# A change to a kernel

A Trainium2 kernel in raw Bass. Each change is traced through the code before it is run; then its result is given, and at the end why.

## The inputs

From the reference program:

~~~python
kernel_name = 'mk_flamingo_gated_d2_seqx_r8_d9e3c0'
~~~

The reference program's inputs, by name, type and shape:

~~~text
x: float32 [4, 256, 128]
ctx_1024: float32 [4, 256, 128]
g_xattn: float32 [2]
g_ffn: float32 [2]
L0_xattn_W_q: float32 [128, 128]
L0_xattn_W_k: float32 [128, 128]
L0_xattn_W_v: float32 [128, 128]
L0_xattn_b_v: float32 [128]
L0_xattn_W_o: float32 [128, 128]
L0_xattn_b_o: float32 [128]
L0_ffn_A: float32 [6, 100, 16]
L0_ffn_B: float32 [6, 16, 128]
L0_ffn_w_gate: float32 [128, 6]
L0_ffn_wt_w: float32 [128, 128]
L0_ffn_wt_b: float32 [128]
L0_ffn_wd_w: float32 [128, 128]
L0_ffn_wd_b: float32 [128]
L0_ffn_scale: float32 [1]
L1_xattn_Wq: float32 [128, 512]
L1_xattn_Wk: float32 [128, 512]
L1_xattn_Wv: float32 [128, 512]
L1_xattn_Wo: float32 [512, 128]
L1_xattn_bo: float32 [128]
L1_ffn_W1: float32 [8, 128, 512]
L1_ffn_b1: float32 [8, 512]
L1_ffn_W2: float32 [8, 512, 128]
L1_ffn_b2: float32 [8, 128]
L1_ffn_Wr: float32 [128, 8]
L1_ffn_br: float32 [8]
L1_ffn_gamma: float32 [128]
L1_ffn_beta: float32 [128]
~~~

## The kernel

This version passes the check below. Parts that the changes do not touch are left out, as marked.

~~~python
from contextlib import ExitStack
import concourse.bass as bass
from concourse import mybir
B, S, D = 4, 256, 128
P = 128
NT = B * S // P
H0, D0 = 16, 8
NX, NL, NR = 6, 100, 16
EL, ELT = 120, 5
D1 = 64
# ... lines 11 to 19 stand in the diff
V_G, V_BO0, V_BO1, V_WDB, V_GAM, V_BET, V_BR, V_SC = 0, 4, 132, 260, 388, 516, 644, 652
NVEC = 653
C_ID, C_MASK, C_L0, C_W6, C_IOTA = 0, 128, 384, 389, 395
NCONST = 403
M0 = -6
# ... lines 25 to 27 left out
STEPS = range(M0, M1 + 2 * B + 2)
ON_PE = ("mT", "oT", "wo0", "xT", "gate", "q", "wo1", "r1", "r2", "r3", "base")
def events(g, late):
# ... lines 31 to 62 left out
        put(M1 + 2.5 + 2 * b, "fin", b)
        put(M1 + 3.5 + 2 * b, "out", b)
# ... lines 65 to 77 stand in the diff
        uses += [ev for late in (0, 1) for ev in events(g, late) if ev[0] in ON_PE]
    return uses
def build_program(nc, x, ctxT, w0, wo0, ab, wtd, wgate, vecs, cols, w1, wo1, wr, b12, w12, consts,
                  out, qk_scr):
# ... lines 82 to 84 left out
    AXX = mybir.AxisListType.X
# ... lines 86 to 89 left out
    with ctx:
        def sb(name, shape, dt=fp32):
            return ctx.enter_context(nc.sbuf_tensor(name, shape, dt))
        def sem(name):
            return ctx.enter_context(nc.semaphore(name))
        W0 = sb("W0", [P, 3, P])
        WO0 = sb("WO0", [P, P])
        AB = sb("AB", [NR, NX * (NL + P)])
        WTD = sb("WTD", [P, 2, P])
        TG = sb("TG", [P, 606])
        VEC = sb("VEC", [P, NVEC])
        COL = sb("COL", [P, 2])
        W1 = sb("W1", [P, 3, F])
# ... lines 103 to 107 left out
        IDB = sb("IDB", [P, P], bf16)
        MSKB = sb("MSKB", [P, 2, P], bf16)
# ... lines 110 to 112 left out
        X = sb("X", [P, NT, D])
        XH = sb("XH", [P, NT, D])
        XT = sb("XT", [P, B * S])
        CT = sb("CT", [P, B * S])
        ST = sb("ST", [P, NT, 6])
# ... lines 118 to 128 stand in the diff
        VAF = VA[:, :, :, :].rearrange("p a b c -> p (a b c)")
# ... lines 130 to 137 stand in the diff
        OD = sb("OD", [P, 2, 2, P])
        ODT = sb("ODT", [P, 2, S])
        VT = sb("VT", [P, NX * NL])
        VP = sb("VP", [EL, ELT, P])
# ... lines 142 to 146 left out
        TE = BIGF[:, 8192:9992].rearrange("p (a n) -> p a n", a=3)
        SM0 = sb("SM0", [P, NT])
        RM0 = sb("RM0", [P, NT])
        PTE = VAF[0:EL, 2048:3328].rearrange("p (a t n) -> p a t n", a=2, t=ELT)
        DL = BIGF[:, 10240:10752].rearrange("p (a n) -> p a n", a=2)
        WS = BIGF[:, 10752:11008]
        CE = VAF[:, 3328:3584]
        ZE = VAF[:, 3584:3840]
# ... lines 155 to 163 stand in the diff
        PT1 = BIGF[:, 3072:6144].rearrange("p (a h j i) -> p a h j i", a=3, h=2, j=2)
        W12 = BIGF[:, 6144:14336].rearrange("p (m n) -> p m n", m=8)
        HT = BIGF[:, 14336:16384].rearrange("p (a f s) -> p a f s", a=2, f=FT)
# ... lines 167 to 188 left out
        PS = ctx.enter_context(nc.psum_tensor("PS", [P, 8, 512], fp32))
        PSF = PS[:, :, :].rearrange("p k n -> p (k n)")
# ... lines 191 to 199 stand in the diff
        s_mv, s_rstd, s_xh, s_xt = map(sem, ("s_mv", "s_rstd", "s_xh", "s_xt"))
# ... lines 201 to 207 stand in the diff
        s_s0, s_mx0, s_mparts, s_mt = map(sem, ("s_s0", "s_mx0", "s_mparts", "s_mt"))
        s_tok, s_tokc, s_vt, s_vtc, s_vp, s_vpc = map(sem, ("s_tok", "s_tokc", "s_vt", "s_vtc", "s_vp", "s_vpc"))
        s_rc1, s_p1p = sem("s_rc1"), sem("s_p1p")
        s_k1, s_k1c = sem("s_k1"), sem("s_k1c")
        s_sta, s_stb, s_pa, s_p0, s_pm, s_av0, s_ots, s_ott, s_od, s_odt = map(
            sem, ("s_sta", "s_stb", "s_pa", "s_p0", "s_pm", "s_av0", "s_ots", "s_ott", "s_od", "s_odt"))
        s_lg, s_te, s_pe, s_pte, s_ptec, s_acc, s_dl = map(
            sem, ("s_lg", "s_te", "s_pe", "s_pte", "s_ptec", "s_acc", "s_dl"))
        s_ce, s_cg, s_ln, s_ws = map(sem, ("s_ce", "s_cg", "s_ln", "s_ws"))
        s_s1, s_nm1, s_e1, s_p1, s_t1, s_pt1a, s_pt1d, s_av1, s_ot1 = map(
            sem, ("s_s1", "s_nm1", "s_e1", "s_p1", "s_t1", "s_pt1a", "s_pt1d", "s_av1", "s_ot1"))
        s_q1, s_lgr, s_er, s_idx, s_dd, s_e2, s_oh, s_oht, s_b1s = map(
            sem, ("s_q1", "s_lgr", "s_er", "s_idx", "s_dd", "s_e2", "s_oh", "s_oht", "s_b1s"))
        d_w12 = [sem(f"d_w12_{b}") for b in range(B)]
        s_h, s_g, s_y, s_yc, s_fin, d_out = map(sem, ("s_h", "s_g", "s_y", "s_yc", "s_fin", "d_out"))
        c_dve, c_pool = sem("c_dve"), sem("c_pool")
        def chain(eng, s):
            count = [0]
            def link(ins):
                count[0] += 1
                ins.then_inc(s, 1)
                eng.wait_ge(s, count[0])
            return link
        block = ctx.enter_context(nc.Block())
# ... lines 232 to 286 stand in the diff
                    e = sp.value_load(IDX[0:1, b, k:k + 1], min_val=0, max_val=NE - 1)
                    sp.dma_start(W12[:, 2 * b + k, :],
                                 w12[bass.ds(e, 1)].rearrange("o p n -> (o p) n")).then_inc(d_w12[b], 16)
            for b in range(B):
                sp.wait_ge(s_fin, b + 1)
                sp.dma_start(out[b * S:(b + 1) * S].rearrange("(t p) d -> p t d", p=P),
                             X[:, 2 * b:2 * b + 2, :]).then_inc(d_out, 16)
            sp.wait_ge(d_out, 16 * B)
        @block.gpsimd
        def _(pool):
            link = chain(pool, c_pool)
# ... lines 298 to 306 stand in the diff
                link(g_.tensor_scalar_add(VE[:, 2 * b:2 * b + 2], MV[:, 2 * b:2 * b + 2, 1], EPS_LN))
                g_.tensor_tensor(RS[:, 2 * b:2 * b + 2], VE[:, 2 * b:2 * b + 2], HALF[:, :],
                                 ALU.pow).then_inc(s_rstd, 1)
            def add_bias(n, off):
                b = n % B
# ... lines 312 to 324 stand in the diff
                g_.tensor_tensor(VEC[:, off:off + D], VEC[:, off:off + D],
                                 TG4[:, gate:gate + 1].to_broadcast([P, D]), ALU.mult)
            link(g_.tensor_tensor(GT[:, :], VEC[:, V_GAM:V_GAM + D],
                                  TG4[:, 3:4].to_broadcast([P, D]), ALU.mult))
            pool.wait_ge(s_xh, B)
            for b in range(B):
                add_bias(b, V_BO0)
            def mask0(n):
                pool.wait_ge(s_p0, n + 1)
                pt = PT0[:, n % 3]
# ... lines 335 to 344 left out
            for g in STEPS:
                if 0 <= g < 4 * B:
                    mask0(g)
                if g == E0 + 5:
                    pool.wait_ge(s_av0, 4 * B)
                    g_.memset(VAF[:, 0:2048], 0.0).then_inc(s_qz, 1)
                if 1 <= g - A1 < 4 * B + 1:
                    normalise1(g - A1 - 1)
                for ev in events(g, 0) + events(g, 1):
# ... lines 354 to 356 left out
                    if kind == "exp0":
                        pool.wait_ge(s_ce, b + 1)
                        link(g_.tensor_scalar(ZE[:, :], CE[:, :], 0.0, EPS_LOG, ALU.is_equal, ALU.mult))
                        g_.tensor_tensor(CE[:, :], CE[:, :], ZE[:, :], ALU.add).then_inc(s_cg, 1)
# ... lines 361 to 371 left out
                    if kind == "fin":
                        rstd(4 * B + b)
# ... lines 374 to 388 stand in the diff
            a.activation(IDB[:, :], ident, ACT.Copy)
            a.activation(MSKB[:, :, :], CST[:, C_MASK:C_MASK + 2 * P].rearrange("p (a b) -> p a b", a=2),
                         ACT.Copy).then_inc(s_cst, 1)
            def project(b):
                copy_xT(0, b)
                act.wait_ge(s_qk, b + 1)
                a.activation(SPLIT[b][:, 0:7:6], banks(4 + b % 2).rearrange("p (a t) -> p a t", a=2),
                             ACT.Copy).then_inc(s_hi, 1)
                act.wait_ge(s_v0p, b + 1)
                a.activation(VA[:, 2 * b:2 * b + 2, :, 0:8],
                             banks(6, 256).rearrange("p (t h d) -> p t h d", t=2, h=H0),
                             ACT.Copy).then_inc(s_v0, 1)
            def expert_tokens(t):
                if t == 0:
                    act.wait_ge(s_tok, 1)
                    a.activation(TG[:, 0:300], banks(2, 300), ACT.Copy)
                    a.activation(TG[:, 306:606], banks(3, 300), ACT.Copy).then_inc(s_tokc, 1)
# ... lines 406 to 423 stand in the diff
                src = banks(KV_BANK[m])
                if j < 2:
                    dst = KT1[:, 2 * j:2 * j + 2, b * S:(b + 1) * S]
# ... lines 427 to 447 stand in the diff
                             ACT.Copy).then_inc(s_ptec, 1)
            def exps_te(n):
                act.wait_ge(s_te, n + 1)
                a.activation(TE[:, n % 3, :], TE[:, n % 3, :], ACT.Exp, scale=D ** -0.5,
                             accum_out=SM0[:, n:n + 1]).then_inc(s_pe, 1)
            def exps1(n):
                act.wait_ge(s_nm1, n + 1)
                for h in range(2):
                    for it in range(2):
                        last = a.activation(PR[:, n % 3, h, it, :],
                                            banks(2 * (n % 2) + h)[:, it * S:(it + 1) * S], ACT.Exp,
                                            scale=D1 ** -0.5, bias=NM1[:, n % 2, 2 * h + it:2 * h + it + 1],
                                            accum_out=SM1[:, n % 2, 2 * h + it:2 * h + it + 1])
                last.then_inc(s_e1, 1)
            def probs1(n):
                act.wait_ge(s_t1, n + 1)
                a.activation(PT1[:, n % 3, 1].rearrange("p j i -> p (j i)"), banks(5),
                             ACT.Copy).then_inc(s_pt1a, 1)
            def outs1(p):
                act.wait_ge(s_av1, 2 * p + 2)
                a.activation(OT1[:, (p // 2) % 2, 2 * (p % 2):2 * (p % 2) + 2, :],
                             banks(6).rearrange("p (c t) -> p c t", c=2), ACT.Copy).then_inc(s_ot1, 1)
            def gelu(m):
# ... lines 471 to 474 left out
                for f in range(FT):
                    last = a.activation(HT[:, m % 2, f, :], banks(2 * (m % 2), 1024)[:, f * S:(f + 1) * S],
                                        ACT.Gelu, bias=B1S[:, m // 2, f, m % 2:m % 2 + 1])
                last.then_inc(s_g, 1)
            def event(ev):
                kind, b = ev[0], ev[-1]
# ... lines 481 to 487 stand in the diff
                    a.activation(ODT[:, b % 2, :], misc[:, 0:S], ACT.Identity, bias=COL[:, 0:1]).then_inc(s_odt, 1)
                if kind == "xT":
                    copy_xT(ev[1], b)
                if kind == "exp0":
# ... lines 492 to 494 left out
                    a.activation(CE[:, :], DL[:, b % 2, :], ACT.Exp, scale=VEC[:, V_SC:V_SC + 1]).then_inc(s_ce, 1)
# ... lines 496 to 500 left out
                if kind == "q":
# ... lines 502 to 505 left out
                    for h in range(2):
                        rows = slice(64 * h, 64 * h + 64)
# ... lines 508 to 510 left out
                if kind == "r1b":
                    act.wait_ge(s_lgr, b + 1)
                    a.activation(ER[:, b, :], LG[:, b, :], ACT.Exp, bias=MR[:, b:b + 1],
                                 accum_out=SR[:, b:b + 1]).then_inc(s_er, 1)
                if kind == "r1c":
                    act.wait_ge(s_dd, b + 1)
                    a.activation(E2[:, b:b + 1], DD[:, b:b + 1], ACT.Exp).then_inc(s_e2, 1)
# ... lines 518 to 527 stand in the diff
                    exps_te(g - E0 - 1)
                if E0 + 2 <= g < E0 + 2 + NT:
# ... lines 530 to 542 left out
        def _(dve):
            v = nc.vector
            link = chain(dve, c_dve)
# ... lines 546 to 555 left out
            def x_tiles(b):
                return b, (X[:, 2 * b, :], X[:, 2 * b + 1, :])
            def apply_norm(layer, b):
                dve.wait_ge(s_rstd, B * layer + b + 1)
                for t in (2 * b, 2 * b + 1):
# ... lines 561 to 572 stand in the diff
                ps = banks(4 + b % 2).rearrange("p (a t) -> p a t", a=2)
# ... lines 574 to 600 stand in the diff
                z = banks(6).rearrange("p (i h c) -> p i h c", i=2, h=8)
                link(v.reciprocal(RC0[:, :, :], z[:, :, :, 8]))
                v.tensor_tensor(OD[:, b % 2, :, 64 * half:64 * half + 64].rearrange("p i (h d) -> p i h d", h=8),
                                z[:, :, :, 0:8], RC0[:, :, :].unsqueeze(3).to_broadcast([P, 2, 8, 8]),
                                ALU.mult).then_inc(s_od, 1)
            def add_wo(use, b, gate, off, nbias):
# ... lines 607 to 609 left out
                ins = v.scalar_tensor_tensor(xs, misc[:, off:off + S], TG4[:, gate:gate + 1], xs, ALU.mult, ALU.add)
# ... lines 611 to 613 left out
            def prepare_te(n):
# ... lines 615 to 622 left out
                v.tensor_tensor(TE[:, n % 3, :].rearrange("p (a e l) -> p a e l", a=2, e=3), lg,
                                SH6[:, k, :].rearrange("p (a e) -> p a e", a=2).unsqueeze(3).to_broadcast(
                                    [P, 2, 3, NL]), ALU.subtract).then_inc(s_te, 1)
            def finish_te(n):
# ... lines 627 to 633 left out
                v.scalar_tensor_tensor(dl, acc[:, 0:D], RM0[:, n:n + 1], dl, ALU.mult, ALU.add).then_inc(s_dl, 1)
# ... lines 635 to 640 left out
            def normalise1(n):
# ... lines 642 to 645 left out
                for it in range(2):
                    pr = PR[:, n % 3, 0, it, :]
                    last = v.tensor_scalar(pr, pr, RC1[:, k, it:it + 1], None, ALU.mult)
# ... lines 649 to 651 left out
                v.tensor_copy(PT1[:, n % 3, 0].rearrange("p j i -> p (j i)"), banks(4)).then_inc(s_pt1d, 1)
            def event(ev):
# ... lines 654 to 663 stand in the diff
                    add_wo("wo1", b, 1, 0, B + b + 1)
# ... lines 665 to 691 left out
                if kind == "r1b":
# ... lines 693 to 696 left out
                    v.tensor_tensor(DD[:, b:b + 1], TOP[:, b, 1:2], TOP[:, b, 0:1], ALU.subtract).then_inc(s_dd, 1)
# ... lines 698 to 730 left out
                if kind == "fin":
                    stats((b, (yb[:, 0:D], yb[:, D:2 * D])))
                    dve.wait_ge(s_mv, 4 * B + b + 1)
                    for t in range(2):
                        yt = yb[:, t * D:(t + 1) * D]
                        v.scalar_tensor_tensor(yt, yt, MV[:, 2 * b + t, 0:1], GT[:, :], ALU.subtract,
                                               ALU.mult).then_inc(s_yg, 1)
                if kind == "out":
                    dve.wait_ge(s_rstd, 4 * B + b + 1)
                    dve.wait_ge(s_yg, 2 * b + 2)
                    dve.wait_ge(s_xbo, 2 * B + b + 1)
                    for t in range(2):
                        last = v.scalar_tensor_tensor(xs[:, t, :], yb[:, t * D:(t + 1) * D],
                                                      RS[:, 2 * b + t:2 * b + t + 1], xs[:, t, :], ALU.mult, ALU.add)
# ... lines 745 to 755 stand in the diff
                    finish_te(g - E0 - 4)
# ... lines 757 to 773 left out
        def _(pe):
            mm = nc.tensor.matmul
# ... lines 776 to 802 left out
            def project(b):
                transpose_x(0, b)
                cols = slice(b * S, (b + 1) * S)
                if b == 0:
                    pe.wait_ge(d_w0, 16)
                if b % 2 == 0:
                    pe.wait_ge(d_ctx[b // 2], 16)
                if b >= 2:
                    pe.wait_ge(s_parts, b - 1)
                bank = banks(4 + b % 2)
                mm(bank[:, S:2 * S], W0[:, 1, :], CT[:, cols], start=True, stop=True)
                pe.wait_ge(s_xt, b + 1)
                mm(bank[:, 0:S], W0[:, 0, :], XT[:, cols], start=True, stop=True).then_inc(s_qk, 1)
                if b >= 1:
                    pe.wait_ge(s_v0, b)
                for t in range(2):
                    last = mm(banks(6)[:, t * P:(t + 1) * P], CT[:, b * S + t * P:b * S + (t + 1) * P],
                              W0[:, 2, :], start=True, stop=True)
                last.then_inc(s_v0p, 1)
            def expert_tokens(t):
                if t == 0:
                    pe.wait_ge(d_ab, 48)
                    for e in range(NX):
                        last = mm(banks(2 + e // 3)[:, (e % 3) * NL:(e % 3 + 1) * NL],
                                  AB[:, NX * NL + e * P:NX * NL + (e + 1) * P], AB[:, e * NL:(e + 1) * NL],
                                  start=True, stop=True)
                    last.then_inc(s_tok, 1)
# ... lines 830 to 836 stand in the diff
                    pe.wait_ge(s_vtc, 1)
                    for i in range(ELT):
                        last = mm(banks(2, 640)[0:EL, i * P:(i + 1) * P], VT[:, i * EL:(i + 1) * EL], WTD[:, 1, :],
# ... lines 840 to 863 stand in the diff
                                  CT[:, b * S:(b + 1) * S], start=True, stop=True)
                else:
# ... lines 866 to 935 stand in the diff
                pe.wait_ge(s_ots, pp + 1)
                if pp >= 1:
                    pe.wait_ge(s_od, pp)
                for it in range(2):
                    for q in range(2):
                        last = nc.tensor.transpose(banks(6)[:, (2 * it + q) * P:(2 * it + q + 1) * P],
                                                   OTS[:, pp % 2, q * S + it * P:q * S + (it + 1) * P], ident)
                last.then_inc(s_ott, 1)
            def logits(n):
                if n == 0:
                    pe.wait_ge(s_p0, 4 * B)
                    pe.wait_ge(s_k1c, 4 * B)
# ... lines 948 to 952 left out
                mm(banks(2 * (n % 2) + 1, 300), xt, TG[:, 306:606], start=True, stop=True).then_inc(s_lg, 1)
            def transpose_te(n):
                pe.wait_ge(s_pe, n + 1)
                if n == 0:
                    pe.wait_ge(s_ots, 2 * B)
# ... lines 958 to 1003 left out
            def outputs1(n):
# ... lines 1005 to 1011 left out
                for jt in range(2):
                    for h in range(2):
                        rows = slice(64 * h, 64 * h + 64)
# ... lines 1015 to 1044 left out
            def event(ev):
# ... lines 1046 to 1050 left out
                if kind == "mT":
                    pe.wait_ge(s_mparts, b + 1)
# ... lines 1053 to 1059 stand in the diff
                        last = nc.tensor.transpose(misc[:, it * P:(it + 1) * P], OD[:, b % 2, it, :], ident)
                elif kind == "wo0":
                    pe.wait_ge(s_odt, b + 1)
                    if b == 0:
                        pe.wait_ge(d_late, 64)
                    for it in range(2):
                        last = mm(misc[:, S + it * P:S + (it + 1) * P], ODT[:, b % 2, it * P:(it + 1) * P],
                                  WO0[:, :], start=True, stop=True)
# ... lines 1068 to 1091 left out
                elif kind == "r3":
                    pe.wait_ge(s_oht, b + 1)
                    for f in range(FT):
                        last = mm(misc[:, 2 * f:2 * f + 2], B12[:, f * P:(f + 1) * P], OHT[:, b, 0:2, 0],
                                  start=True, stop=True)
                elif kind == "base":
                    pe.wait_ge(s_oht, b + 1)
                    for t in range(2):
                        last = mm(misc[:, t * P:(t + 1) * P], OHT[:, b, 2, :], B12[:, F:F + P], start=True, stop=True)
# ... lines 1101 to 1111 stand in the diff
                    scores1(n)
                if M1 <= g < M1 + 2 * B:
                    hidden(g - M1)
# ... lines 1115 to 1128 stand in the diff
                    transpose_te(g - E0 - 2)
                if E0 + 3 <= g < E0 + 3 + NT:
# ... lines 1131 to 1140 left out
def kernel(**inputs):
# ... lines 1142 to 1146 left out
    fp = np.float32
    c = np.zeros((P, NCONST), fp)
    c[:, C_ID:C_ID + P] = np.eye(P, dtype=fp)
    row, col = np.mgrid[0:P, 0:P]
    for it in range(2):
        keep = (col < row) | ((row == 0) & (col == 0) & (it == 0))
        c[:, C_MASK + it * P:C_MASK + (it + 1) * P] = np.where(keep, fp(0), fp(-BIG))
    flat = np.arange(EL)[:, None] + EL * np.arange(ELT)[None, :]
# ... lines 1155 to 1161 stand in the diff
        "w0": np.stack([by_feature(i["L0_xattn_W_q"]), by_feature(i["L0_xattn_W_k"]), i["L0_xattn_W_v"]], 1),
        "wo0": i["L0_xattn_W_o"],
        "ab": cat([i["L0_ffn_A"].transpose(2, 0, 1).reshape(NR, NX * NL),
                   i["L0_ffn_B"].transpose(1, 0, 2).reshape(NR, NX * D)], 1),
        "wtd": np.stack([i["L0_ffn_wt_w"].T, i["L0_ffn_wd_w"].T], 1),
        "wgate": i["L0_ffn_w_gate"],
        "vecs": cat([np.stack([i["g_xattn"], i["g_ffn"]], 0).reshape(4)[[0, 1, 2, 3]], i["L0_xattn_b_o"],
# ... lines 1169 to 1186 left out
    args.append(nc.dram_tensor("qk_scr", (B, 2, 6, P, S), mybir.dt.bfloat16, kind="Internal").ap())
# ... lines 1188 to 1190 left out
~~~

## The check

Each version is built for the chip and then run in the instruction-level simulator with its race detector on. The run must end, and the outputs must be finite and agree with the reference within bounds. A version can fail by a data race, a semaphore race, a deadlock, NaN or inf, wrong values, a read of memory that it has not written, or a refusal by the build. The simulator fills memory that was never written with NaN and refuses most reads of bytes that still belong to an earlier tile.

## Change 1, to the kernel above

~~~diff
--- before.py
+++ after.py
@@ -11,9 +11,11 @@
 NE, F = 8, 512
 FT = F // P
 KR = 6 * D0
-KV_LATE = 4 * B - 9
-KV_BANK = [6] * 3 + [4, 5, 6] * 2 + [m % 2 for m in range(KV_LATE)]
-KZ = 96
+KS = KR + 2
+KV_FIRST = 8
+KV_BANK = [m % 2 for m in range(KV_FIRST)] + [6, 4, 5, 6, 4, 5, 6, 4]
+UNITS = ((1, 0), (1, 1), (0, 0), (1, 2), (1, 3), (0, 1))
+NU = len(UNITS)
 BIG = 1.0e30
 EPS_LN = 1e-5
 EPS_LOG = 1.1920928955078125e-07
@@ -65,13 +67,19 @@
     return at
 def kvs(g):
     t = g - M0
-    if t < 3:
-        return [t]
+    if t < 4:
+        return [KV_FIRST + t]
     if t < 6:
-        return [2 * t - 3, 2 * t - 2]
-    if 4 * B <= t < 4 * B + KV_LATE:
-        return [t - KV_LATE]
+        return [KV_FIRST + 2 * t - 4, KV_FIRST + 2 * t - 3]
     return []
+def units(g):
+    t = g - M0
+    if t >= 4 * B:
+        return []
+    n = NU * (t // 4) + (0, 1, 3, 4)[t % 4]
+    return [n, n + 1] if t % 2 else [n]
+PROLOGUE = (("project", 0), ("project", 1), ("kv", 0), ("tokens", 0), ("kv", 1), ("project", 2), ("kv", 2),
+            ("tokens", 1), ("kv", 3), ("project", 3), ("kv", 4), ("tokens", 2), ("kv", 5), ("kv", 6), ("kv", 7))
 def misc_uses():
     uses = [("xT", 0, b) for b in range(B)]
     for g in STEPS:
@@ -118,11 +126,13 @@
         MV = sb("MV", [P, NT, 2])
         VE = sb("VE", [P, NT])
         RS = sb("RS", [P, NT])
-        QK = sb("QK", [P, 2, B, H0 * S], bf16)
+        POOLED = sb("POOLED", [P, 16384])
+        BIGF = POOLED[:, :]
+        QK = BIGF[:, 0:8192].bitcast(bf16).rearrange("p (a b n) -> p a b n", a=2, b=B)
+        QKh = QK.rearrange("p a b (h t) -> p a b h t", t=S)
+        SPLIT = [BIGF[:, 8192 + 1536 * b:8192 + 1536 * (b + 1)].bitcast(bf16).rearrange(
+            "p (k t) -> p k t", k=12) for b in range(B)]
         ONE = sb("ONE", [2, S], bf16)
-        QKZ = QK[0:KZ, :, :, :].rearrange("p a b n -> p a (b n)").bitcast(fp32)
-        QKh = QK[:, :, :, :].rearrange("p a b (h t) -> p a b h t", h=H0)
-        BIGF = QK[:, :, :, :].rearrange("p a b n -> p (a b n)").bitcast(fp32)
         PARTS = sb("PARTS", [P, 2, 12, S], bf16)
         VA = sb("VA", [P, NT, H0, 32])
         PT0 = sb("PT0", [P, 3, 4, 384])
@@ -130,8 +140,8 @@
         PT0F = PT0[:, :, :, :].rearrange("p a b c -> p (a b c)")
         PARTF = PARTS[:, :, :, :].rearrange("p a b c -> p (a b c)").bitcast(fp32)
         RES = PT0F[:, 2048:3072].rearrange("p (a n) -> p a n", a=2)
-        MX0 = sb("MX0", [P, B, 2, H0])
-        MP = sb("MP", [P, B, 2, 2, H0], bf16)
+        MX0 = sb("MX0", [P, B, 2, 2, H0 // 2])
+        MP = sb("MP", [P, B, 2, 2, 2, H0 // 2], bf16)
         MT = sb("MT", [32, 2, S], bf16)
         OTS = PARTF[:, 0:1024].rearrange("p (a n) -> p a n", a=2)
         RC0 = sb("RC0", [P, 2, 8])
@@ -155,9 +165,6 @@
         LNV = VAF[:, 3840:4096]
         KT1 = sb("KT1", [P, 4, B * S])
         V1 = sb("V1", [P, NT, F])
-        V1F = V1[:, :, :].rearrange("p t n -> p (t n)").bitcast(bf16)
-        SPLIT = [PARTS[:, 0], PARTS[:, 1]] + [V1F[:, 12 * S * i:12 * S * (i + 1)].rearrange(
-            "p (k t) -> p k t", k=12) for i in range(2)]
         QT1 = VAF[:, 0:2048].rearrange("p (c h s) -> p c h s", c=4, h=2)
         OT1 = PT0F[:, 0:2048].rearrange("p (a c s) -> p a c s", a=2, c=4)
         PR = BIGF[:, 0:3072].rearrange("p (a h i j) -> p a h i j", a=3, h=2, i=2)
@@ -191,9 +198,9 @@
         def banks(k, n=512):
             return PSF[:, 512 * k:512 * k + n]
         misc = banks(7)
-        d_x = [sem(f"d_x_{i}") for i in range(2)]
+        d_x = [sem(f"d_x_{i}") for i in range(3)]
         d_ctx = [sem(f"d_ctx_{i}") for i in range(2)]
-        d_c, d_w0, d_wt, d_vec, s_yg = map(sem, ("d_c", "d_w0", "d_wt", "d_vec", "s_yg"))
+        d_c, d_w0, d_wt, d_vec, d_g, s_yg = map(sem, ("d_c", "d_w0", "d_wt", "d_vec", "d_g", "s_yg"))
         d_w1, d_ab, d_late = map(sem, ("d_w1", "d_ab", "d_late"))
         s_cst, s_tanh, s_qz = map(sem, ("s_cst", "s_tanh", "s_qz"))
         s_xbo = sem("s_xbo")
@@ -201,7 +208,7 @@
         s_mp7, s_mc7 = sem("s_misc_full"), sem("s_misc_free")
         s_qk, s_hi, s_res, s_mid, s_parts = map(sem, ("s_qk", "s_hi", "s_res", "s_mid", "s_parts"))
         s_v0p, s_v0, s_va0 = sem("s_v0p"), sem("s_v0"), sem("s_va0")
-        d_one0, d_one, s_zero, s_zero_k, s_one = map(sem, ("d_one0", "d_one", "s_zero", "s_zero_k", "s_one"))
+        d_one, s_one = map(sem, ("d_one", "s_one"))
         d_scr = [sem(f"d_scr_{b}") for b in range(B)]
         d_qk = [sem(f"d_qk_{b}") for b in range(B)]
         d_shift = [sem(f"d_shift_{b}") for b in range(B)]
@@ -232,55 +239,48 @@
         @block.sync
         def _(sp):
             xr = x.rearrange("(t p) d -> p t d", p=P)
-            sp.dma_start(X[:, 0:4, :], xr[:, 0:4, :]).then_inc(d_x[0], 16)
             half = B * S // 2
+            sp.dma_start(X[:, 0:2, :], xr[:, 0:2, :]).then_inc(d_x[0], 16)
             sp.dma_start(W0[:, :, :], w0).then_inc(d_w0, 16)
             sp.dma_start(CT[:, 0:half], ctxT[:, 0:half]).then_inc(d_ctx[0], 16)
-            sp.dma_start(X[:, 4:8, :], xr[:, 4:8, :]).then_inc(d_x[1], 16)
+            sp.dma_start(X[:, 2:4, :], xr[:, 2:4, :]).then_inc(d_x[1], 16)
+            sp.dma_start(X[:, 4:8, :], xr[:, 4:8, :]).then_inc(d_x[2], 16)
+            sp.dma_start(W1[:, :, :], w1).then_inc(d_w1, 16)
             sp.dma_start(CT[:, half:2 * half], ctxT[:, half:2 * half]).then_inc(d_ctx[1], 16)
-            sp.dma_start(COL[:, :], cols).then_inc(d_wt, 16)
             sp.dma_start(AB[:, :], ab).then_inc(d_ab, 16)
             sp.dma_start(WTD[:, :, :], wtd).then_inc(d_ab, 16)
             sp.dma_start(TG[:, 300:306], wgate).then_inc(d_ab, 16)
-            sp.dma_start(W1[:, :, :], w1).then_inc(d_w1, 16)
+            sp.dma_start(COL[:, :], cols).then_inc(d_wt, 16)
+            sp.wait_ge(s_one, 1)
+            for r in range(2):
+                sp.dma_start(QK[64 * r + KR:64 * r + KS, 1, :, :].rearrange("p b (h t) -> p (b h) t", t=S),
+                             ONE[:, :].unsqueeze(1).to_broadcast([2, B * H0 // 2, S])).then_inc(d_one, 16)
             def split_out(b):
                 sp.wait_ge(s_parts, b + 1)
                 sp.dma_start(qk_scr[b].rearrange("a k p t -> p (a k) t"),
                              SPLIT[b]).then_inc(d_scr[b], 16)
             def split_in(b):
-                sp.wait_ge(s_zero, b + 1)
                 sp.wait_ge(d_scr[b], 16)
-                sp.dma_start(QK[0:KR, :, b, :],
-                             qk_scr[b].rearrange("a k (r h) t -> (k r) a (h t)", h=H0)).then_inc(d_qk[b], 16)
-            def ones(k, s):
-                sp.dma_start(QK[KR:KR + 2, 1, k, :].rearrange("p b (h t) -> p (b h) t", t=S),
-                             ONE[:, :].unsqueeze(1).to_broadcast([2, (k.stop - k.start) * H0, S])).then_inc(s, 16)
-            sp.wait_ge(s_one, 1)
-            sp.wait_ge(s_zero, 1)
-            sp.wait_ge(s_zero_k, 1)
-            ones(slice(0, 1), d_one0)
-            for ready, parts in ((s_hi, ((0, 0), (0, 3), (0, 5), (6, 6), (6, 7), (6, 8))),
-                                 (s_mid, ((1, 1), (1, 4), (9, 9), (9, 10))), (s_parts, ((2, 2), (11, 11)))):
-                sp.wait_ge(ready, 1)
-                for src, k in parts:
-                    sp.dma_start(QK[k % 6 * D0:(k % 6 + 1) * D0, k // 6, 0, :].rearrange("r (h t) -> r h t", h=H0),
-                                 SPLIT[0][:, src, :]).then_inc(d_qk[0], 16)
+                for r in range(2):
+                    src = qk_scr[b].rearrange("a k (d q h) t -> q (k d) a (h t)", q=2, d=D0)
+                    sp.dma_start(QK[64 * r:64 * r + KR, :, b, :], src[r]).then_inc(d_qk[b], 16)
+            split_out(0)
+            split_in(0)
             split_out(1)
             split_out(2)
-            sp.wait_ge(s_zero, B)
-            ones(slice(1, B), d_one)
             split_in(1)
             split_out(3)
             split_in(2)
+            sp.dma_start(WO0[:, :], wo0).then_inc(d_late, 16)
             split_in(3)
-            sp.dma_start(WO0[:, :], wo0).then_inc(d_late, 16)
             sp.dma_start(WO1[:, :, :], wo1).then_inc(d_late, 16)
             sp.dma_start(WR[:, :], wr).then_inc(d_late, 16)
             sp.dma_start(B12[:, :], b12).then_inc(d_late, 16)
             for b in range(B):
                 sp.wait_ge(s_mt, b + 1)
-                sp.dma_start(QK[KR:KR + 2, 0, b, :].rearrange("k (h t) -> k h t", h=H0),
-                             MT[:, b % 2, :]).then_inc(d_shift[b], 16)
+                for r in range(2):
+                    sp.dma_start(QK[64 * r + KR:64 * r + KS, 0, b, :].rearrange("k (h t) -> k h t", t=S),
+                                 MT[16 * r:16 * r + 16, b % 2, :]).then_inc(d_shift[b], 16)
             for b in range(B):
                 sp.wait_ge(s_idx, b + 1)
                 for k in range(2):
@@ -298,9 +298,6 @@
             g_ = nc.gpsimd
             g_.memset(HALF[:, :], -0.5)
             g_.memset(ONE[:, :], 1.0).then_inc(s_one, 1)
-            def zero_qk(b):
-                w = H0 * S // 2
-                g_.memset(QKZ[:, :, b * w:(b + 1) * w], 0.0).then_inc(s_zero, 1)
             def rstd(n):
                 b = n % B
                 pool.wait_ge(s_mv, n + 1)
@@ -312,13 +309,10 @@
                 xs = X[:, 2 * b:2 * b + 2, :]
                 g_.tensor_tensor(xs, xs, VEC[:, off:off + D].unsqueeze(1).to_broadcast([P, 2, D]),
                                  ALU.add).then_inc(s_xbo, 1)
-            g_.memset(QKZ[:, 0, 0:H0 * S // 2], 0.0).then_inc(s_zero, 1)
+            g_.memset(VA[:, :, :, 8:9], 1.0)
+            g_.memset(VA[:, :, :, 9:32], 0.0).then_inc(s_va0, 1)
             for b in range(B):
                 rstd(b)
-            for b in range(1, B):
-                zero_qk(b)
-            g_.memset(VA[:, :, :, 8:9], 1.0)
-            g_.memset(VA[:, :, :, 9:32], 0.0).then_inc(s_va0, 1)
             pool.wait_ge(d_vec, 16)
             pool.wait_ge(s_tanh, 1)
             for off, gate in ((V_BO0, 0), (V_BO1, 1), (V_BET, 3)):
@@ -374,15 +368,16 @@
         @block.scalar
         def _(act):
             a = nc.scalar
+            act.dma_start(VEC[:, 0:V_BO0], vecs[0:V_BO0].partition_broadcast(P)).then_inc(d_g, 16)
             act.dma_start(CST[:, :], consts).then_inc(d_c, 16)
-            act.dma_start(VEC[:, :], vecs.partition_broadcast(P)).then_inc(d_vec, 16)
+            act.dma_start(VEC[:, V_BO0:NVEC], vecs[V_BO0:NVEC].partition_broadcast(P)).then_inc(d_vec, 16)
             def wait_misc(*use):
                 act.wait_ge(s_mp7, MISC[use] + 1)
             def copy_xT(layer, b):
                 wait_misc("xT", layer, b)
                 kw = {"accum_out": MS[:, b:b + 1]} if layer == 3 else {}
                 a.activation(XT[:, b * S:(b + 1) * S], misc[:, 0:S], ACT.Identity, **kw).then_inc(s_xt, 1)
-            act.wait_ge(d_vec, 16)
+            act.wait_ge(d_g, 16)
             a.activation(TG4[:, :], VEC[:, V_G:V_G + 4], ACT.Tanh).then_inc(s_tanh, 1)
             a.preload_act_table_set("natural_log_exp_and_others")
             act.wait_ge(d_c, 16)
@@ -406,18 +401,13 @@
                 if t == 1:
                     act.wait_ge(s_vt, 1)
                     act.wait_ge(d_wt, 16)
-                    a.activation(VT[:, 0:300], banks(0, 300), ACT.Identity, bias=COL[:, 1:2])
-                    a.activation(VT[:, 300:600], banks(1, 300), ACT.Identity, bias=COL[:, 1:2]).then_inc(s_vtc, 1)
+                    a.activation(VT[:, 0:300], banks(2, 300), ACT.Identity, bias=COL[:, 1:2])
+                    a.activation(VT[:, 300:600], banks(3, 300), ACT.Identity, bias=COL[:, 1:2]).then_inc(s_vtc, 1)
                 if t == 2:
                     act.wait_ge(s_vp, 1)
                     for i in range(ELT):
                         a.activation(VP[:, i, :], banks(2, 640)[0:EL, i * P:(i + 1) * P], ACT.Copy,
                                      scale=CST[0:EL, C_L0 + i:C_L0 + i + 1]).then_inc(s_vpc, 1)
-            for b in range(B):
-                project(b)
-                if b == 1:
-                    expert_tokens(0)
-            expert_tokens(1)
             def kv(m):
                 act.wait_ge(s_k1, m + 1)
                 b, j = divmod(m, 4)
@@ -427,21 +417,22 @@
                     src = src.rearrange("p (c t) -> p c t", c=2)
                 else:
                     dst = V1[:, 2 * b + j - 2, :]
-                    if m == 2:
-                        for i in (2, 3):
-                            act.wait_ge(d_scr[i], 16)
                 a.activation(dst, src, ACT.Copy).then_inc(s_k1c, 1)
+            for kind, i in PROLOGUE:
+                {"project": project, "kv": kv, "tokens": expert_tokens}[kind](i)
             def exps0(n):
                 if n >= 3:
                     act.wait_ge(s_av0, n - 2)
-                act.wait_ge(s_sta, n + 1)
-                a.activation(PT0[:, n % 3, :, 0:256],
-                             banks(2, 1024).rearrange("p (h i) -> p h i", h=4),
-                             ACT.Exp, scale=D0 ** -0.5).then_inc(s_pa, 1)
-                act.wait_ge(s_stb, n + 1)
-                a.activation(PT0[:, n % 3, :, 256:384],
-                             banks(4).rearrange("p (h i) -> p h i", h=4),
-                             ACT.Exp, scale=D0 ** -0.5).then_inc(s_p0, 1)
+                for i, (full, done) in enumerate(((s_sta, s_pa), (s_stb, s_p0))):
+                    act.wait_ge(full, n + 1)
+                    a.activation(PT0[:, n % 3, i:4:2, :],
+                                 banks(2, 1024).rearrange("p (r n) -> p r n", r=2)[:, :, 0:384],
+                                 ACT.Exp, scale=D0 ** -0.5).then_inc(done, 1)
+            def heads_out(pp):
+                act.wait_ge(s_av0, 2 * pp + 2)
+                if pp >= 2:
+                    act.wait_ge(s_ott, pp - 1)
+                a.activation(OTS[:, pp % 2, :], banks(4 + pp % 2), ACT.Copy).then_inc(s_ots, 1)
             def probs_te(m):
                 act.wait_ge(s_pte, m + 1)
                 a.activation(PTE[:, m % 2].rearrange("p t n -> p (t n)"), banks(4, 640)[0:EL, :],
@@ -481,7 +472,7 @@
                 if kind == "mT":
                     wait_misc("mT", b)
                     if b >= 2:
-                        act.wait_ge(d_shift[b - 2], 16)
+                        act.wait_ge(d_shift[b - 2], 32)
                     a.activation(MT[:, b % 2, :], misc[0:32, 0:128].bitcast(bf16), ACT.Copy).then_inc(s_mt, 1)
                 if kind == "oT":
                     wait_misc("oT", b)
@@ -518,10 +509,10 @@
             for g in STEPS:
                 if 0 <= g < 4 * B:
                     exps0(g)
+                if g >= 3 and g % 2 == 1 and (g - 3) // 2 < 2 * B:
+                    heads_out((g - 3) // 2)
                 for ev in events(g, 0):
                     event(ev)
-                if g == M0:
-                    expert_tokens(2)
                 for m in kvs(g):
                     kv(m)
                 if E0 < g < E0 + 1 + NT:
@@ -561,12 +552,11 @@
                     last = v.tensor_scalar(XH[:, t, :], X[:, t, :], MV[:, t, 0:1], RS[:, t:t + 1],
                                            ALU.subtract, ALU.mult)
                 last.then_inc(s_xh, 1)
-            v.memset(QKZ[:, 1, 0:H0 * S // 2], 0.0).then_inc(s_zero_k, 1)
-            for half in ((0, 1), (2, 3)):
-                dve.wait_ge(d_x[half[0] // 2], 16)
-                for b in half:
+            for batches in ((0, 1), (2, 3)):
+                for b in batches:
+                    dve.wait_ge(d_x[min(b, 2)], 16)
                     stats(x_tiles(b))
-                for b in half:
+                for b in batches:
                     apply_norm(0, b)
             for b in range(B):
                 dve.wait_ge(s_hi, b + 1)
@@ -574,27 +564,21 @@
                 res = RES[:, b % 2, :].rearrange("p (a t) -> p a t", a=2)
                 pt = SPLIT[b]
                 v.tensor_tensor(res, ps, pt[:, 0:7:6], ALU.subtract).then_inc(s_res, 1)
-                if b > 0:
-                    v.tensor_copy(pt[:, 3:6:2], pt[:, 0:1].to_broadcast([P, 2, S]))
-                    v.tensor_copy(pt[:, 7:9], pt[:, 6:7].to_broadcast([P, 2, S]))
+                v.tensor_copy(pt[:, 3:6:2], pt[:, 0:1].to_broadcast([P, 2, S]))
+                v.tensor_copy(pt[:, 7:9], pt[:, 6:7].to_broadcast([P, 2, S]))
                 dve.wait_ge(s_res, b + 1)
                 v.tensor_copy(pt[:, 1:10:8], res).then_inc(s_mid, 1)
                 dve.wait_ge(s_mid, b + 1)
-                if b > 0:
-                    v.tensor_copy(pt[:, 4:11:6], pt[:, 1:10:8])
+                v.tensor_copy(pt[:, 4:11:6], pt[:, 1:10:8])
                 v.tensor_tensor(pt[:, 2:12:9], res, pt[:, 1:10:8], ALU.subtract).then_inc(s_parts, 1)
             def maxima0(n):
-                b, u = divmod(n, 12)
+                b, u = divmod(n, NU)
+                it, k = UNITS[u]
+                hw = 4 - 2 * it
                 dve.wait_ge(s_s0, n + 1)
-                if u < 8:
-                    dst, w = MX0[:, b, 1, 2 * u:2 * u + 2], S
-                else:
-                    dst, w = MX0[:, b, 0, 4 * (u - 8):4 * (u - 8) + 4], P
-                v.tensor_reduce(dst, banks(n % 2).rearrange("p (h j) -> p h j", j=w),
+                v.tensor_reduce(MX0[:, b, it, :, hw * k:hw * (k + 1)],
+                                banks(0, 1024).rearrange("p (r h j) -> p r h j", r=2, h=hw),
                                 AXX, ALU.max, negate=True).then_inc(s_mx0, 1)
-            def heads_out(pp):
-                dve.wait_ge(s_av0, 2 * pp + 2)
-                v.tensor_copy(OTS[:, pp % 2, :], banks(5)).then_inc(s_ots, 1)
             def heads_norm(pp):
                 b, half = divmod(pp, 2)
                 dve.wait_ge(s_ott, pp + 1)
@@ -654,10 +638,11 @@
                 kind, b = ev[0], ev[-1]
                 xs = X[:, 2 * b:2 * b + 2, :]
                 if kind == "mparts":
-                    dve.wait_ge(s_mx0, 12 * b + 12)
-                    link(v.tensor_copy(MP[:, b, :, 0, :], MX0[:, b]))
-                    v.tensor_tensor(MP[:, b, :, 1, :], MX0[:, b], MP[:, b, :, 0, :],
-                                    ALU.subtract).then_inc(s_mparts, 1)
+                    dve.wait_ge(s_mx0, NU * (b + 1))
+                    mx = MX0[:, b].rearrange("p i r h -> p (i r) h")
+                    mp = MP[:, b].rearrange("p i r k h -> p (i r) k h")
+                    link(v.tensor_copy(mp[:, :, 0, :], mx))
+                    v.tensor_tensor(mp[:, :, 1, :], mx, mp[:, :, 0, :], ALU.subtract).then_inc(s_mparts, 1)
                 if kind == "wo0":
                     add_wo("wo0", b, 0, S, b + 1)
                 if kind == "wo1":
@@ -745,11 +730,8 @@
                     last.then_inc(s_fin, 1)
             for g in STEPS:
                 n = g - A1
-                if g < M0 + 4 * B:
-                    for i in range(3):
-                        maxima0(3 * (g - M0) + i)
-                if g >= 3 and g % 2 == 1 and (g - 3) // 2 < 2 * B:
-                    heads_out((g - 3) // 2)
+                for i in units(g):
+                    maxima0(i)
                 if g >= 4 and g % 2 == 0 and (g - 4) // 2 < 2 * B:
                     heads_norm((g - 4) // 2)
                 if E0 + 4 <= g < E0 + 4 + NT:
@@ -830,7 +812,7 @@
                 if t == 1:
                     pe.wait_ge(s_tokc, 1)
                     for i in range(2):
-                        last = mm(banks(i)[:, 0:300], WTD[:, 0, :], TG[:, 306 * i:306 * i + 300],
+                        last = mm(banks(2 + i)[:, 0:300], WTD[:, 0, :], TG[:, 306 * i:306 * i + 300],
                                   start=True, stop=True)
                     last.then_inc(s_vt, 1)
                 if t == 2:
@@ -840,24 +822,19 @@
                                   start=True, stop=True)
                     last.then_inc(s_vp, 1)
             pe.wait_ge(d_c, 16)
-            for b in range(B):
-                project(b)
-                if b == 1:
-                    expert_tokens(0)
-            expert_tokens(1)
             def kv(m):
                 b, j = divmod(m, 4)
                 if m == 0:
                     pe.wait_ge(d_w1, 16)
+                if m == KV_FIRST:
                     pe.wait_ge(s_v0, B)
-                if m == 3:
                     pe.wait_ge(s_parts, B)
+                if m == 2 * 4:
+                    pe.wait_ge(d_ctx[1], 16)
                 bank = banks(KV_BANK[m])
                 before = [i for i in range(m) if KV_BANK[i] == KV_BANK[m]]
                 if before:
                     pe.wait_ge(s_k1c, before[-1] + 1)
-                elif KV_BANK[m] < 2:
-                    pe.wait_ge(s_mx0, 12 * B)
                 if j < 2:
                     for c in range(2):
                         last = mm(bank[:, c * S:(c + 1) * S], W1[:, 1, (2 * j + c) * P:(2 * j + c + 1) * P],
@@ -866,70 +843,69 @@
                     t = 2 * b + j - 2
                     last = mm(bank, CT[:, t * P:(t + 1) * P], W1[:, 2, :], start=True, stop=True)
                 last.then_inc(s_k1, 1)
+            for kind, i in PROLOGUE:
+                {"project": project, "kv": kv, "tokens": expert_tokens}[kind](i)
             def scores0(n):
-                b, u = divmod(n, 12)
+                b, u = divmod(n, NU)
+                it, k = UNITS[u]
+                hw = 4 - 2 * it
                 if n == 0:
-                    pe.wait_ge(s_vtc, 1)
-                    pe.wait_ge(d_one0, 16)
-                if n == 12:
-                    pe.wait_ge(d_one, 16)
+                    pe.wait_ge(s_k1c, KV_FIRST)
                 if u == 0:
-                    pe.wait_ge(d_qk[b], 16 if b else 12 * 16)
-                if n >= 2:
-                    pe.wait_ge(s_mx0, n - 1)
-                if u < 8:
-                    view = banks(n % 2).rearrange("p (h j) -> p h j", h=2)
-                    mm(view[:, :, P:2 * P], IDB[:, :], MSKB[:, 1:2, :].to_broadcast([P, 2, P]),
+                    pe.wait_ge(d_qk[b], 32)
+                if n >= 1:
+                    pe.wait_ge(s_mx0, n)
+                for r in range(2):
+                    if it == 1:
+                        diag = banks(r).rearrange("p (h j) -> p h j", h=2)[:, :, P:2 * P]
+                    else:
+                        diag = banks(r).rearrange("p (h j) -> p h j", h=4)
+                    mm(diag, IDB[:, :], MSKB[:, it:it + 1, :].to_broadcast([P, hw, P]),
                        start=True, stop=False, skip_group_check=True)
-                    for g in range(2):
-                        h = 2 * u + g
-                        last = mm(view[:, g, :], QKh[0:KZ, 0, b, h, P:2 * P], QKh[0:KZ, 1, b, h, :],
-                                  start=False, stop=True, skip_group_check=True)
-                else:
-                    view = banks(n % 2).rearrange("p (h j) -> p h j", h=4)
-                    mm(view, IDB[:, :], MSKB[:, 0:1, :].to_broadcast([P, 4, P]),
-                       start=True, stop=False, skip_group_check=True)
-                    for g in range(4):
-                        h = 4 * (u - 8) + g
-                        last = mm(view[:, g, :], QKh[0:KZ, 0, b, h, 0:P], QKh[0:KZ, 1, b, h, 0:P],
-                                  start=False, stop=True, skip_group_check=True)
+                w = S if it else P
+                for g in range(hw):
+                    for r in range(2):
+                        rows = slice(64 * r, 64 * r + KR)
+                        last = mm(banks(r)[:, g * w:(g + 1) * w], QKh[rows, 0, b, hw * k + g, it * P:(it + 1) * P],
+                                  QKh[rows, 1, b, hw * k + g, 0:w], start=False, stop=True, skip_group_check=True)
                 last.then_inc(s_s0, 1)
             pe.wait_ge(s_cst, 1)
-            def scores0T(n):
+            def scores0T(n, i):
                 b, hg = divmod(n, 4)
-                if hg == 0:
-                    pe.wait_ge(d_shift[b], 16)
-                if n == 0:
-                    pe.wait_ge(s_k1c, 4 * B - KV_LATE)
-                    pe.wait_ge(s_vpc, ELT)
-                else:
-                    pe.wait_ge(s_pa, n)
-                for g in range(4):
-                    h = 4 * hg + g
-                    last = mm(banks(2, 1024)[:, g * S:(g + 1) * S], QKh[0:KZ, 1, b, h, 0:P],
-                              QKh[0:KZ, 0, b, h, :], start=True, stop=True)
-                last.then_inc(s_sta, 1)
-                if n >= 1:
+                if i == 0 and hg == 0:
+                    pe.wait_ge(d_shift[b], 32)
+                    if b == 0:
+                        pe.wait_ge(d_one, 32)
+                        pe.wait_ge(s_vpc, ELT)
+                if i == 1:
+                    pe.wait_ge(s_pa, n + 1)
+                elif n:
                     pe.wait_ge(s_p0, n)
-                for g in range(4):
-                    h = 4 * hg + g
-                    last = mm(banks(4)[:, g * P:(g + 1) * P], QKh[0:KZ, 1, b, h, P:2 * P],
-                              QKh[0:KZ, 0, b, h, P:2 * P], start=True, stop=True)
-                last.then_inc(s_stb, 1)
+                h = 2 * hg + i
+                for r in range(2):
+                    rows = slice(64 * r, 64 * r + KS)
+                    mm(banks(2 + r)[:, 0:S], QKh[rows, 1, b, h, 0:P], QKh[rows, 0, b, h, :],
+                       start=True, stop=True)
+                for r in range(2):
+                    rows = slice(64 * r, 64 * r + KS)
+                    last = mm(banks(2 + r)[:, S:S + P], QKh[rows, 1, b, h, P:2 * P], QKh[rows, 0, b, h, P:2 * P],
+                              start=True, stop=True)
+                last.then_inc(s_stb if i else s_sta, 1)
             def outputs0(n):
                 b, hg = divmod(n, 4)
                 if n == 0:
                     pe.wait_ge(s_v0, B)
                     pe.wait_ge(s_va0, 1)
+                    pe.wait_ge(s_k1c, 4 * B)
                 pe.wait_ge(s_pm, n + 1)
-                if n >= 2 and n % 2 == 0:
-                    pe.wait_ge(s_ots, n // 2)
+                if n >= 4 and n % 2 == 0:
+                    pe.wait_ge(s_ots, n // 2 - 1)
                 half = n % 2 * S
                 for jt in range(2):
                     for g in range(4):
                         rows = slice(32 * g, 32 * g + 32)
                         src = PT0[:, n % 3, g, 0:256] if jt == 0 else PT0[:, n % 3, g, 256:384]
-                        last = mm(banks(5)[rows, half + jt * P:half + S], VA[:, 2 * b + jt, 4 * hg + g, :], src,
+                        last = mm(banks(4 + n // 2 % 2)[rows, half + jt * P:half + S], VA[:, 2 * b + jt, 4 * hg + g, :], src,
                                   start=(jt == 0), stop=(jt == 1), skip_group_check=True)
                 last.then_inc(s_av0, 1)
             def transpose_heads(pp):
@@ -1053,7 +1029,7 @@
                     out16 = misc[0:32, 0:128].bitcast(bf16)
                     for it in range(2):
                         last = nc.tensor.transpose(out16[:, it * P:(it + 1) * P],
-                                                   MP[:, b, it].rearrange("p k h -> p (k h)"), IDB[:, :])
+                                                   MP[:, b, it].rearrange("p r k h -> p (r k h)"), IDB[:, :])
                 elif kind == "oT":
                     pe.wait_ge(s_od, 2 * b + 2)
                     for it in range(2):
@@ -1101,11 +1077,10 @@
                 last.then_inc(s_mp7, 1)
             for g in STEPS:
                 n = g - A1
-                if g < M0 + 4 * B:
-                    scores0(3 * (g - M0))
-                    scores0(3 * (g - M0) + 1)
+                for i in units(g)[:1]:
+                    scores0(i)
                 if 0 <= g < 4 * B:
-                    scores0T(g)
+                    scores0T(g, 0)
                 if E0 <= g < E0 + NT:
                     logits(g - E0)
                 if 0 <= n < 4 * B:
@@ -1115,14 +1090,14 @@
                 for ev in events(g, 0):
                     if ev[0] in ON_PE:
                         event(ev)
-                if g == M0:
-                    expert_tokens(2)
                 for m in kvs(g):
                     kv(m)
-                if g < M0 + 4 * B:
-                    scores0(3 * (g - M0) + 2)
                 if 2 <= g < 4 * B + 2:
                     outputs0(g - 2)
+                for i in units(g)[1:]:
+                    scores0(i)
+                if 0 <= g < 4 * B:
+                    scores0T(g, 1)
                 if g >= 4 and g % 2 == 0 and (g - 4) // 2 < 2 * B:
                     transpose_heads((g - 4) // 2)
                 if E0 + 2 <= g < E0 + 2 + NT:
@@ -1155,7 +1130,8 @@
     c[:EL, C_L0:C_L0 + ELT] = (flat % NL != 0).astype(fp)
     c[:, C_W6:C_W6 + 6] = np.arange(NX, 0, -1, dtype=fp)
     c[:, C_IOTA:C_IOTA + NE] = np.arange(NE, dtype=fp)
-    by_feature = lambda w: w.reshape(D, H0, D0).transpose(0, 2, 1).reshape(D, D)
+    heads = np.array([[4 * (h // 2) + 2 * r + h % 2 for h in range(H0 // 2)] for r in range(2)])
+    by_feature = lambda w: w.reshape(D, H0, D0)[:, heads, :].transpose(0, 3, 1, 2).reshape(D, D)
     arrays = {
         "x": i["x"].reshape(B * S, D),
         "ctxT": i["ctx_1024"].reshape(B * S, D).T,
~~~

### Trace

1. Hunks in order.
- Constants: KS = 50; KV_BANK becomes banks 0/1 for m 0–7, then 6,4,5,6,4,5,6,4; UNITS has six entries.
- Schedule: `kvs`, new `units`, PROLOGUE.
- Buffers: POOLED [P,16384] holds QK (0:8192) and SPLIT (8192:14336). MX0 and MP are reshaped. SPLIT leaves PARTS and V1.
- Semaphores: d_x has three, d_g is new, and s_zero, s_zero_k and d_one0 go.
- SP: load order, ones, split_in and shift DMAs per half r.
- Pool: zeroing removed, VA memset earlier.
- ACT: VEC load split, VT from banks 2/3, prologue, exps0 per i, heads_out moved in.
- DVE: norm waits, full copies for b = 0, maxima0 over two banks, mparts.
- PE: prologue, scores0 in two row halves, scores0T(n,i), outputs0 in banks 4/5.
- Host: `heads` permutation.

2. Space. QK was 2·4·4096 bf16 = 65536 bytes per partition; POOLED is 16384 fp32 = 65536. MX0 and MP keep their element counts. No growth.

3. Does the weight permutation meet the split reads? `heads[r][h] = 4*(h//2)+2*r+h%2`, transposed to (D, d, r, h), gives partition = d·16 + r·8 + h. The read is `"a k (d q h) t -> q (k d) a (h t)"`. The k stride is 128·256 and the d stride 16·256 with count 8, so (k d) merges into 48 rows. Destination `QK[64*r:64*r+KR, :, b, :]` is [48,2,2048] and the source [48,2,2048]. Two DMAs give 32, and PE has `pe.wait_ge(d_qk[b], 32)`, the full total, so sharing one semaphore is harmless.

4. Split parts at b = 0. DVE now fills 3,5 from 0; 7,8 from 6; 1,9 from res; 4,10 from 1,9 after `s_mid`; 2,11 last. All twelve are written before `s_parts`, and `split_out(0)` waits on it. Row pairs (0,6),(1,7),(2,8),(3,9),(4,10),(5,11) give the six products. No part is unwritten.

5. Is removing the zero fill safe? scores0 reads `slice(64 * r, 64 * r + KR)`, exactly the rows split_in writes. scores0T reads KS = 50 rows: K rows 48,49 from the ones DMAs (`d_one` 32), Q rows 48,49 from the shift DMAs (`d_shift[b]` 32). Rows 50–63 and 114–127 are never read, so NaN there stays out.

6. The shift rows. MP is [P,B,it,r,k,h]; the transpose of `"p r k h -> p (r k h)"` gives row 16r+8k+h. The DMA takes `MT[16 * r:16 * r + 16, ...]` into two rows k with eight heads each. It matches. MT reuse waits `d_shift[b - 2], 32`.

7. scores0 and maxima0. n = 0: it = 1, k = 0, hw = 2, w = 256; the mask goes to columns 128:256 of each head in bank r with start, then heads 0,1 per half without start, so columns 0:128 have clear bits and are overwritten while the diagonal accumulates. n = 2: it = 0, hw = 4, w = 128, heads 0–3. n = 5: it = 0, k = 1, heads 4–7. The reduce views `"p (r h j)"` as [P,2,hw,512/hw] into [P,2,hw]. Heads 0–7 are covered for both it values.
   Do the row tiles share a bank? The Trainium skill's PSUM page forbids different row tiles in one bank at once; half 0 writes bank 0 and half 1 bank 1. In scores0T they write 2 and 3. The masks use all rows, and a half matmul on the same bank shares those rows; matmuls complete in program order by the TensorE page. Start partitions 0 and 64 are legal tile rows.

8. Single buffering of banks 0/1: `if n >= 1: pe.wait_ge(s_mx0, n)`. units: t = 0 [0]; t = 1 [1,2]; t = 2 [3]; t = 3 [4,5]; t = 15 [22,23]. mparts waits 6(b+1), reached at t = 4b+3, the same step as the old count of 12. The first unit waits `s_k1c` 8, after every prologue kv in banks 0/1.

9. kv banks. m = 0..7 alternate 0,1, each waiting the copy of the previous user. m = 8 waits `s_v0` 4 and `s_parts` 4, which free banks 6, 4 and 5. m = 11 waits 9, m = 15 waits 13. kvs: t = 0..3 gives 8..11, t = 4 gives 12,13, t = 5 gives 14,15; sixteen in all. Batches 0 and 1 need the first half of CT, awaited in project(0). PE and ACT run the same PROLOGUE tuple. project(2) waits `s_parts` 1, which depends on DVE, Pool and the earlier ACT hi copy. No cycle there.

10. Tokens: banks 2,3 are written, copied (`s_tokc`), rewritten, copied (`s_vtc`), rewritten for VP; scores0T(0,0) waits `s_vpc` 5. Closed by those counts.

11. exps0. With i = 0 both halves of local head 2hg, with i = 1 head 2hg+1; global slot is 2r+i, and `PT0[:, n % 3, i:4:2, :]` hits i and i+2. PE waits `s_pa` n+1 before i = 1, and `s_p0` n before the next i = 0. Banks 2/3 are never written while ACT reads.

12. heads_out on ACT. pp = 0 reads bank 4 after `s_av0` 2; pp = 1 bank 5. outputs0(4) waits `s_ots` 1, the earlier reader of bank 4. OTS slot reuse at pp = 2 waits `s_ott` 1. outputs0(0) waits `s_k1c` 16, covering kv in 4, 5 and 6. transpose_te(0) waits `s_ots` 8 before bank 4/5 reuse.

13. Could the split of scores0T deadlock? ACT's exps0(g) now waits for `s_stb`, which PE issues after `events(g, 0)`, kvs and outputs0(g−2). A PE early event that needs an ACT event of the same step would close a cycle, as would logits(0), which waits `s_p0` 16, if E0 were 15. The event times and E0 stand in left-out lines. What shows: outputs0(g−2) needs only mask0(g−2); ACT's heads_out(pp) at 2pp+3 needs outputs0(2pp+1), issued earlier in that PE step; transpose_heads comes a step later. Events of step g−1 on ACT follow exps0(g−1), whose scores PE has already issued. No printed cycle; a residual risk remains.

14. VEC split. ACT waits only `d_g` for columns 0:4. Its later read of V_SC is far downstream; Pool waits `d_vec` before its bias additions, which signal `s_xbo`, and `add_wo` is given that count (its wait line is left out).

15. Aliases in BIGF. TE, DL and WS lie on SPLIT; their writers follow logits, which follow every `d_qk`, which follows every `d_scr`. PR, PT1 and W12 lie on QK and SPLIT, and their writers come after the layer-0 scores. RES lies in PT0 slot 1, first overwritten by exps0(1), after all PE waits on parts. X loads: b = 0,1,2,3 wait d_x 0,1,2,2, matching the three slices.

16. Weighing. Layout, head order, counts and bank ownership agree. The riskiest new access is the two-bank read of banks 2/3 between the split scores0T halves, closed by `pe.wait_ge(s_pa, n + 1)` and `pe.wait_ge(s_p0, n)`. The main doubt is a deadlock through unseen event times. The forecast is a pass.

Verdict before the run: it passes the check (chance of passing: 80 in 100).

### Result

The version passed the check. It also gave the right result on a Trainium2 chip.

## Why change 1 passed

A near version was refused by the build:

~~~text
AssertionError: Scalar1 must be a float or in SBUF/PSUM, got SBTensorHandle(name='BIG', shape=VecI64([128, 16384]), dtype=dt.float32, base_partition=0, manual_sbuf_range=None, manual_base_name=None, donated_from=None)
  line 1164, in kernel: build_program(nc, *args)
  line 533, in build_program: @block.vector
  line 754, in _: event(ev)
  line 665, in event: link(v.tensor_scalar(NB6[:, b, :, :], T1[:, :, :], BIG, None, ALU.mult))
~~~

From that version to this one:

~~~diff
--- before.py
+++ after.py
@@ -127,6 +127,6 @@
         VE = sb("VE", [P, NT])
         RS = sb("RS", [P, NT])
-        BIG = sb("BIG", [P, 16384])
-        BIGF = BIG[:, :]
+        POOLED = sb("POOLED", [P, 16384])
+        BIGF = POOLED[:, :]
         QK = BIGF[:, 0:8192].bitcast(bf16).rearrange("p (a b n) -> p a b n", a=2, b=B)
         QKh = QK.rearrange("p a b (h t) -> p a b h t", t=S)
@@ -1030,5 +1030,5 @@
                     for it in range(2):
                         last = nc.tensor.transpose(out16[:, it * P:(it + 1) * P],
-                                                   MP[:, b, it].rearrange("p k h -> p (k h)"), IDB[:, :])
+                                                   MP[:, b, it].rearrange("p r k h -> p (r k h)"), IDB[:, :])
                 elif kind == "oT":
                     pe.wait_ge(s_od, 2 * b + 2)
~~~

The place that broke most easily is a name. The module sets `BIG = 1.0e30`, a float the kernel still uses: the message prints `link(v.tensor_scalar(NB6[:, b, :, :], T1[:, :, :], BIG, None, ALU.mult))`, a line left out above. The near version named the shared buffer `BIG = sb("BIG", [P, 16384])` in `build_program`. By Python's scoping, the nested vector block then took the SBUF tensor handle for that operand, and the builder refused: `Scalar1 must be a float or in SBUF/PSUM, got SBTensorHandle(name='BIG', shape=VecI64([128, 16384])`. The name and shape in the message identify the buffer exactly. The repair also mends a second line, the PE transpose of `MP`, whose pattern `p k h` names three axes of a view that now has four; that line comes after the vector block where the build stopped, so the message does not speak of it.

`POOLED = sb("POOLED", [P, 16384])` keeps the float visible, while `BIGF = POOLED[:, :]` still serves every alias. The rule comes from the message; the shadowing comes from the code. The host mask uses `BIG` in `kernel`, a different function, so it kept the float in both versions.

The rest of the change holds through its counts. From one `scores0T` call to the next, banks 2 and 3 are rewritten only after `pe.wait_ge(s_pa, n + 1)` or `pe.wait_ge(s_p0, n)`. Row halves write different banks, as the Trainium skill's PSUM page requires of concurrent row tiles, and each half reads only rows that its DMAs fill.

The trace in hindsight. The forecast was right. One sentence of step 13 is too strong: `outputs0` needs more than `mask0`, since it also waits for `s_ots` from n = 4 on even n and for `s_v0`, `s_va0` and `s_k1c` at n = 0. Those all come from earlier steps, so the step's conclusion stands. Steps 3 to 7 and 11 decided it: head order, filled rows and the single pair of banks 2/3.

Step 2 counted the bytes of POOLED, and step 15 followed its aliases, but no step asked whether the new buffer's name hides a module constant; that was the fault the build reported in the near version.

Step 13 rested on left-out event times and E0; the pass settles that no deadlock arises there. Step 14 rested partly on left-out waits before V_SC and in `add_wo`; the simulator's pass shows no race in its run, and the chip run gave the right result.

To carry over. When a change introduces a buffer name in a builder function, check it against module constants used by nested blocks, because an assignment there replaces a float operand by a tensor handle.
